# A change to a kernel

A Trainium2 kernel in raw Bass. Each change is traced through the code before it is run; then its result is given, and at the end why.

## The inputs

From the reference program:

~~~python
kernel_name = 'mk_seq_preln_d2_jaxref_r8_4c7b14'
~~~

The reference program's inputs, by name, type and shape:

~~~text
L0_attn_z: float32 [4, 1024, 128]
L0_attn_W_qkv: float32 [384, 128]
L0_ffn_w_gate: float32 [352, 128]
L0_ffn_w_up: float32 [352, 128]
L0_ffn_w_down: float32 [128, 352]
L1_attn_w_qkv: float32 [384, 128]
L1_attn_w_out: float32 [128, 128]
L1_attn_b_out: float32 [128]
L1_ffn_router_w: float32 [128, 8]
L1_ffn_w1: float32 [8, 128, 512]
L1_ffn_w2: float32 [8, 512, 128]
L1_ffn_bias: float32 [1, 1, 128]
~~~

## The kernel

This version passes the check below. Parts that the changes do not touch are left out, as marked.

~~~python
from contextlib import ExitStack
import numpy as np
import concourse.bass as bass
from concourse import mybir
F32 = mybir.dt.float32
BF16 = mybir.dt.bfloat16
I32 = mybir.dt.int32
U32 = mybir.dt.uint32
ALU = mybir.AluOpType
ACT = mybir.ActivationFunctionType
AX = mybir.AxisListType
B, N, D = 4, 1024, 128
H, DH = 16, 8
P = 128
TOK = B * N
T = TOK // P
TB = N // P
CH = 512
NCH = TOK // CH
TC = CH // P
HG = 4
G = B * H // HG
VH = DH + 1
VW = 32
PARTS = 3
# ... lines 26 to 28 left out
I = 352
# ... lines 30 to 47 left out
        self.engine, self.sem, self.n = engine, sem, 0
# ... lines 49 to 52 left out
    def link(self, instruction):
        self.engine.wait_ge(self.sem, self.inc(instruction))
def bc(ap, n):
    return ap.unsqueeze(2).broadcast_to([ap.shape[0], ap.shape[1], n])
class Program:
    def __init__(self, nc, ctx):
        self.nc, self.ctx = nc, ctx
        self.X = ctx.enter_context(nc.sbuf_tensor("X", [P, T, D], F32))
        self.stats = ctx.enter_context(nc.sbuf_tensor("stats", [P, T, 6], F32))
# ... lines 62 to 64 left out
        self.qs = nc.dram_tensor("q_parts", [PARTS, B * D, N], BF16, kind="Internal").ap()
        self.ks = nc.dram_tensor("k_parts", [PARTS, B * D, N], BF16, kind="Internal").ap()
# ... lines 67 to 69 left out
        self.made = [nc.dram_tensor(f"tokens_made{k}", [TOK, D], F32, kind="Internal").ap() for k in range(2)]
class FfnWeights:
    def __init__(self, p, c):
        nc = p.nc
        def sb(name, shape):
            return c.enter_context(nc.sbuf_tensor(name, shape, F32))
# ... lines 76 to 88 left out
    def load(self, sp, w_gate, w_up, w_down):
        sp.dma_start(self.rawd[:, :], w_down).then_inc(self.s_w, 16)
        for k, w in enumerate((w_gate, w_up)):
            sp.dma_start(self.raw[:, 3 * k:3 * k + 2, :], w[0:2 * P, :].rearrange("(t q) d -> q t d", q=P)).then_inc(self.s_w, 16)
        sp.wait_ge(self.s_z, 2)
        for k, w in enumerate((w_gate, w_up)):
            sp.dma_start(self.raw[0:FC[2][1], 3 * k + 2, :], w[2 * P:I, :]).then_inc(self.s_w, 16)
# ... lines 96 to 102 left out
    def quantise_some(self, dve, u):
# ... lines 104 to 108 left out
        part, i = (u - 2) // 5, (u - 2) % 5
        if part > 1:
            return
        ch = self.steps
# ... lines 113 to 175 left out
def norm_sqrt(act, sem, at, rstd, s_std):
    act.wait_ge(sem, at)
    act.activation(rstd[:, :], rstd[:, :], ACT.Sqrt).then_inc(s_std, 1)
def project_phase(p, w_qkv, stacks, fw):
# ... lines 180 to 182 left out
    RING = 3
    STORES = 5
    with ExitStack() as c:
        def sb(name, shape, dt=F32):
            return c.enter_context(nc.sbuf_tensor(tag + name, shape, dt))
        def sem(name):
            return c.enter_context(nc.semaphore(name))
        mv, rstd = sb("mv", [P, T, 2]), sb("rstd", [P, T])
        xn, xt = sb("xn", [P, T, D]), sb("xt", [P, TOK])
        raw, w = sb("raw", [P, 3, D]), sb("w", [P, 3, D])
        rest = sb("rest", [P, RING, CH])
        part = [sb(f"part{i}", [P, PARTS, CH], BF16) for i in range(STORES - 1)] + [fw.spare]
# ... lines 195 to 199 left out
        s_p0, s_rest, s_p1, s_p2 = sem("part0_made"), sem("rest_made"), sem("part1_made"), sem("part2_made")
        s_w, s_wt, s_wk = sem("weights_loaded"), sem("weights_turned"), sem("weights_kept")
        s_vk = sem("values_kept")
        s_st = [sem(f"parts_stored{i}") for i in range(STORES)]
        block = c.enter_context(nc.Block())
        dst = [p.qs, p.ks]
        units = [(ci, k) for ci in range(NCH) for k in range(kinds)]
# ... lines 207 to 213 left out
        use = {what: n for n, what in enumerate(order)}
        @block.tensor
        def _(pe):
# ... lines 217 to 220 left out
            def bank(u):
                if u >= 2:
                    pe.wait_ge(s_tk, u - 1)
                return psT[u % 2]
# ... lines 225 to 232 left out
            for ci in range(NCH):
                if ci + 1 < NCH:
                    turn(ci + 1)
                pe.wait_ge(s_tk, use["x", ci] + 1)
                rhs = xt[:, ci * CH:(ci + 1) * CH]
                for k in range(kinds):
                    u = ci * kinds + k
                    if u >= RING:
                        pe.wait_ge(s_rest, u - RING + 1)
# ... lines 242 to 248 left out
        def _(act):
            act.wait_ge(s_wt, 1)
            by_kind = psQ[0][:, 0:3 * D].rearrange("p (a h c d) -> p c a d h", a=HG, c=3, d=DH)
            for k in range(2):
                act.activation(w[:, k, :].rearrange("p (a d h) -> p a d h", a=HG, d=DH), by_kind[:, k, :, :, :],
                               ACT.Copy).then_inc(s_wk, 1)
            act.activation(w[:, 2, :].rearrange("p (h d) -> p h d", d=DH),
                           psQ[0][:, 0:3 * D].rearrange("p (h c d) -> p c h d", c=3, d=DH)[:, 2, :, :],
                           ACT.Copy).then_inc(s_wk, 1)
            norm_sqrt(act, s_d, NORM_AT, rstd, s_std)
            def keep_inputs(ci):
                act.wait_ge(s_t, use["x", ci] + 1)
                act.activation(xt[:, ci * CH:(ci + 1) * CH], psT[use["x", ci] % 2][:, :], ACT.Copy).then_inc(s_tk, 1)
            def keep_values(ci):
                act.wait_ge(s_t, use["v", ci] + 1)
                b, at = ci * CH // N, ci * CH % N // P
                act.activation(stacks.values[:, b * HG:(b + 1) * HG, at:at + TC, :].rearrange("p g t w -> p t g w"),
                               psT[use["v", ci] % 2][:, :].rearrange("p (t g w) -> p t g w", t=TC, g=HG),
                               ACT.Copy).then_inc(s_tk, 1)
                if ci == N // CH - 1:
                    act.wait_ge(s_tk, use["v", ci] + 1)
                    act.sem_inc(s_vk, 1)
            def second_part(u):
                act.wait_ge(s_rest, u + 1)
                act.activation(part[u % STORES][:, 1, :], rest[:, u % RING, :], ACT.Copy).then_inc(s_p1, 1)
            keep_inputs(0)
            for u, (ci, k) in enumerate(units):
                if k == 0 and ci + 1 < NCH:
                    keep_inputs(ci + 1)
                if u >= STORES:
                    act.wait_ge(s_st[u % STORES], 16 * (u // STORES))
                act.wait_ge(s_q, u + 1)
                act.activation(part[u % STORES][:, 0, :], psQ[u % RING][:, :], ACT.Copy).then_inc(s_p0, 1)
# ... lines 282 to 287 left out
        def _(dve):
            ch = Chain(dve, s_d)
            norm_steps(p, dve, ch, mv, rstd, xn, s_std)
            def take_rest(u):
                dve.wait_ge(s_p0, u + 1)
                if u >= RING:
                    dve.wait_ge(s_p2, u - RING + 1)
                dve.tensor_tensor(rest[:, u % RING, :], psQ[u % RING][:, :], part[u % STORES][:, 0, :], ALU.subtract).then_inc(s_rest, 1)
# ... lines 296 to 301 left out
        def _(pool):
            stacks.clear(pool)
            for u in range(U):
                pool.wait_ge(s_p1, u + 1)
# ... lines 306 to 308 left out
            pool.wait_ge(stacks.s_clear, stacks.CLEARS)
# ... lines 310 to 312 left out
        def _(sp):
# ... lines 314 to 318 left out
            for u, (ci, k) in enumerate(units):
                b, at = ci * CH // N, ci * CH % N
                sp.wait_ge(s_p2, u + 1)
                sp.dma_start(dst[k][:, b * D:(b + 1) * D, at:at + CH].rearrange("j p n -> p j n"),
                             part[u % STORES][:, :, :]).then_inc(s_st[u % STORES], 16)
                if u >= AFTER:
                    if u == AFTER:
                        for i in range(STORES):
                            sp.wait_ge(s_st[i], 16 * len(range(i, u + 1, STORES)))
                        sp.wait_ge(stacks.s_clear, stacks.CLEARS)
                    for to, src, s_ld in first_group[:SHARE]:
                        sp.dma_start(to, src).then_inc(s_ld, 16)
                    del first_group[:SHARE]
            for i in range(STORES):
                sp.wait_ge(s_st[i], 16 * len(range(i, U, STORES)))
class Values:
    def __init__(self, p, c, tag, values):
# ... lines 336 to 338 left out
        self.s_clear = c.enter_context(nc.semaphore(tag + "cleared"))
# ... lines 340 to 343 left out
class Plain(Values):
    CLEARS = 6
    SETS = 3
    def __init__(self, p, c, values):
        super().__init__(p, c, "plain_", values)
        nc = p.nc
        self.sources = (p.qs, p.ks)
        self.tops = [[c.enter_context(nc.sbuf_tensor(f"plain_top{n}_{i}", [P, HG // 2, N], BF16))
                      for i in range(self.SETS)] for n in range(2)]
        self.rest = [[c.enter_context(nc.sbuf_tensor(f"plain_rest{n}_{i}", [P, HG // 2, N], BF16))
# ... lines 354 to 358 left out
    def clear(self, pool):
        for i in range(2):
            pool.memset(self.rest[0][i][:, :, :].bitcast(F32), 0.0).then_inc(self.s_clear, 1)
            pool.memset(self.rest[1][i][:, :, :], 1.0).then_inc(self.s_clear, 1)
            pool.memset(self.v[i][:, :, :, :], 1.0).then_inc(self.s_clear, 1)
# ... lines 364 to 387 left out
    def first_copies(self):
        return [(to, src, self.s_lt[0]) for to, src in self.top_copies(0)] + [
            (to, src, self.s_lr[0]) for to, src in self.rest_copies(0)]
    def load_tops(self, sp, g):
        for to, src in self.top_copies(g):
            sp.dma_start(to, src).then_inc(self.s_lt[g % self.SETS], 16)
    def load_rests(self, sp, g):
        for to, src in self.rest_copies(g):
            sp.dma_start(to, src).then_inc(self.s_lr[g % 2], 16)
class Rotary(Values):
    def __init__(self, p, c):
        super().__init__(p, c, "rotary_", None)
        nc = p.nc
        self.sources = (p.qs, p.ks, p.qr, p.kr)
        self.stacks = [[c.enter_context(nc.sbuf_tensor(f"rotary_stack{n}_{i}", [P, HG, N], BF16)) for i in range(2)]
                       for n in range(len(self.sources))]
        self.s_ld = [c.enter_context(nc.semaphore(f"stacks_loaded{i}")) for i in range(2)]
        self.CLEARS = 2 * (len(self.sources) + 1)
        self.LOAD = 16 * PARTS * len(self.sources)
    def clear(self, pool):
        for i in range(2):
            for stack in self.stacks:
                pool.memset(stack[i][:, :, :].bitcast(F32), 0.0).then_inc(self.s_clear, 1)
            pool.memset(self.v[i][:, :, :, :], 1.0).then_inc(self.s_clear, 1)
    def copies(self, st, g):
        todo = []
        for n, (stack, src) in enumerate(zip(self.stacks, self.sources)):
            rows = src.rearrange("a (g d h) n -> a g d (h n)", h=HG, d=DH)
            for i in range(PARTS):
                to = stack[st][i * PARTS * DH:(i + 1) * PARTS * DH, :, :].rearrange("r h n -> r (h n)")
                if n % 2:
                    todo.append((to, rows[:, g, :, :].rearrange("a d n -> d a n")))
                else:
# ... lines 421 to 427 stand in the diff
    HALVES = 2 * TB
    UNITS = HALVES * HG
    PAIRS = HG // 2 * TB * 2
    LEAD = 6
    RING = 3
# ... lines 433 to 435 left out
    (tq, tk), (xq, xk), v = stacks.tops, stacks.rest, stacks.v
# ... lines 437 to 449 left out
    use = {x: n for n, x in enumerate(order)}
    with ExitStack() as c:
        def sb(name, shape, dt=F32):
            return c.enter_context(nc.sbuf_tensor(name, shape, dt))
        def sem(name):
            return c.enter_context(nc.semaphore(name))
# ... lines 456 to 477 left out
        def _(pe):
# ... lines 479 to 515 left out
            def av(g, half, part):
                n = g * HALVES + half
                cq, j = half // TB, half % TB
                if part == 0:
                    if half == 0:
                        pe.wait_ge(stacks.s_v, g + 1)
# ... lines 522 to 531 left out
            def tops_of(g):
                pe.wait_ge(stacks.s_lt[g % 3], stacks.TOP_LOAD * (g // 3 + 1))
            def exp_group(g):
                pe.wait_ge(stacks.s_lr[g % 2], stacks.REST_LOAD * (g // 2 + 1))
                pe.wait_ge(s_sh, (g + 1) * (16 * PARTS))
# ... lines 537 to 549 left out
            def earlier(g, half, part):
# ... lines 551 to 575 left out
        def _(act):
            def keep(g, cq):
                act.wait_ge(s_av, g * HALVES + (cq + 1) * TB)
                if cq == 0 and g >= 2:
                    act.wait_ge(s_m, use["merge", g - 2, 0] + 1)
                act.activation(O[g % 2][:, cq * CH:(cq + 1) * CH], psO[:, :], ACT.Copy).then_inc(s_ev, 1)
# ... lines 582 to 597 left out
        def _(dve):
            dve.memset(psO[:, :], 0.0).then_inc(s_oz, 1)
            def reduce_pair(g, m):
# ... lines 601 to 607 left out
                if m == PAIRS - 1:
                    dve.wait_ge(s_r, n + 1)
                    if g:
                        dve.wait_ge(s_m, use["turn", g - 1, 0] + 1)
                    dve.tensor_reduce(nm[:, :], mh[g % 2][:, :, :, :, :].rearrange("p e h t k -> p (e h t) k"), AX.X,
                                      ALU.max, negate=True).then_inc(s_mc, 1)
            def shift_parts(g):
                n = use["turn", g, 0]
                dve.wait_ge(s_m, n + 1)
                if g:
                    dve.wait_ge(s_sh, g * (16 * PARTS))
# ... lines 619 to 691 left out
    at, free = {}, 0
    for i, num in enumerate(NUMS):
        kind, n, h = num
# ... lines 695 to 702 left out
    ch.link(dve.tensor_reduce(amax, v, AX.X, ALU.max, apply_absolute_value=True))
# ... lines 704 to 715 left out
def paced(tasks, banks, kept, patient=()):
    left, done, order = list(tasks), {}, []
    names = {t[0] for t in left}
    vector, bank, now = 0.0, [0.0] * banks, 0.0
    while left:
        best = None
        for t in left:
# ... lines 723 to 734 left out
            if best is None or key < best[0]:
                best = (key, begin, at, t)
        _, begin, at, t = best
        label, kind, cost, needs, first = t
# ... lines 739 to 743 left out
        if kind in ("slot", "vector"):
            vector = end
        if kind == "slot":
            bank[bank.index(min(bank))] = end + 0.5
# ... lines 748 to 756 left out
def middle_tasks(n, U):
    tasks = [(("norm", n, "f"), "vector", 3.8, [("s", n - 1, 1, 1), ("v", n - 1, 1)], 0.0)]
    for c in range(2):
        tasks.append((("apply", n, "f", c), "vector", 1.4, [("norm", n, "f")], 0.0))
        tasks.append((("round_x", n, c), "vector", 5.0, [("apply", n, "f", c)], 0.0))
        tasks.append((("x", n, c), "slot", 0.7, [("round_x", n, c)], 0.0))
    for t in range(TB):
# ... lines 764 to 770 stand in the diff
        for t in range(c * TC, (c + 1) * TC):
# ... lines 772 to 786 stand in the diff
    first = (n * HG - 1) * U + 1.0 if n else 0.0
    tasks.append((("load", n), "other", 0.5, last, first))
    return tasks
def merge_tasks(g, first):
    return [(("m", g, half), "slot", 0.9, [("m", g, half - 1), ("fy", g // HG - 1, half)], first) for half in range(2)]
def choice_tasks(b, first):
    tasks = []
    for c in range(2):
        tasks.append((("fy", b, c), "slot", 0.7, [("m", b * HG + HG - 1, c), ("fo", b, c - 1)], first))
        tasks.append((("fo", b, c), "slot", 0.7, [("fy", b, c)], first))
        tasks.append((("stats_out", b, c), "vector", 1.8, [("fo", b, c)], first))
    tasks.append((("norm", b, "r"), "vector", 3.8, [("stats_out", b, 0), ("stats_out", b, 1), ("ps", b - 1)], first))
    for c in range(2):
        tasks.append((("apply", b, "r", c), "vector", 1.4, [("norm", b, "r")], first))
    for c in range(2):
        tasks.append((("rt", b, c), "slot", 0.7, [("apply", b, "r", c), ("l", b, c - 1)], first))
        tasks.append((("l", b, c), "slot", 0.2, [("rt", b, c)], first))
    tasks.append((("top", b), "vector", 0.5, [("l", b, 0), ("l", b, 1)], first))
    tasks.append((("choice_exp", b), "other", 2.5, [("top", b)], first))
    tasks.append((("choose", b), "vector", 8.0, [("choice_exp", b)], first))
    tasks.append((("ps", b), "slot", 3.0, [("choose", b)], first))
    earlier = [("ps", b)]
    for k, i in [(k, i) for k in range(2 if b < B - 1 else 1) for i in range(TB)]:
        tasks.append((("send", b, k, i), "other", 3.0 if b < B - 1 else 0.2, earlier, first))
        earlier = [("send", b, k, i)]
    return tasks
# ... lines 813 to 815 left out
def late_phase(p, fw, stacks, send, slots, experts, s_sent, rotary, w_qkv, w_out, b_out, router):
# ... lines 817 to 824 left out
    EX, STORES, HTS = 2, 3, TC
    LOAD, v, s_ld = stacks.LOAD, stacks.v, stacks.s_ld
    after = {max(u for u, x in sums.items() if x == ("lone", cq, 0)) + 1: cq for cq in range(2)}
    kept = sorted(g * U + u for g in range(G) for u in after)
    merge_at = max(after) - U + 2.0
    tasks, patient = [], set()
# ... lines 831 to 842 left out
    use, bank_of, earlier = {}, [], []
    for i, plan in enumerate(plans):
        n0 = len(bank_of)
        for _, label in plan:
# ... lines 847 to 853 left out
    by_act, kept_at, counts = set(), {}, {"dve": 0, "act": 0}
    for label, k in use.items():
# ... lines 856 to 858 left out
        engine = "act" if act_keeps else "dve"
        counts[engine] += 1
        kept_at[label] = (engine, counts[engine])
    slot_label = list(use)
    lead_kept = {e: max(kept_at[x][1] for x in slot_label[:LEAD_SLOTS] if kept_at[x][0] == e) for e in ("act", "dve")}
    rows_at, units, hq_at = {}, [], {}
    for plan in plans:
        for _, label in plan:
            if label[0] == "round_x":
                rows_at["x", label[1], label[2]] = len(rows_at) + 1
            if label[0] == "apply" and label[2] != "f":
                rows_at["px" if label[2] == "p" else "rt", label[1], label[3]] = len(rows_at) + 1
            if label[0] in ("a", "s"):
                units.append(label)
            if label[0] == "round_h":
                hq_at[label[1:]] = len(hq_at) + 1
    unit_at = {x: i for i, x in enumerate(units)}
    with ExitStack() as c:
        def sb(name, shape, dt=F32):
            return c.enter_context(nc.sbuf_tensor(name, shape, dt))
        def sem(name):
            return c.enter_context(nc.semaphore(name))
# ... lines 881 to 894 left out
        rest = area[:, 2 * CH:4 * CH].rearrange("p (b n) -> p b n", b=2)
        PART = PARTS * CH // 2
        part = [x.bitcast(BF16).rearrange("p (j n) -> p j n", j=PARTS) for x in (
            area[:, 4 * CH:4 * CH + PART], ht_area[:, 0:PART], ht_area[:, PART:2 * PART])]
        w = sb("l_w", [P, 5, D])
# ... lines 900 to 906 stand in the diff
        top, total = sb("r_top", [P, TB]), sb("r_total", [P, TB])
        lg, e = sb("r_logits", [P, TB, E]), sb("r_ex", [P, TB, E])
        best, which = sb("r_best", [P, TB, 8]), sb("r_which", [P, TB, 8], U32)
        whichf = sb("r_whichf", [P, 2, TB])
        hot, before = sb("r_hot", [P, 2, TB, E]), sb("r_before", [P, 2, TB, E])
        taken, pos, full = sb("r_taken", [P, 2, E]), sb("r_pos", [P, 2, TB]), sb("r_full", [P, 2, TB])
        psS = [c.enter_context(nc.psum_tensor(f"cpsS{i}", [P, 2, CH], F32)) for i in range(3)]
        psO = c.enter_context(nc.psum_tensor("cpsO", [P, CH], F32))
        psB = c.enter_context(nc.psum_tensor("cpsB", [P, CH], F32))
        banks = [psB[:, :]] + [psS[i][:, j, :] for i in range(3) for j in range(2)]
        raw = y[:, 0:4, :]
# ... lines 918 to 923 stand in the diff
        s_w, s_tab, s_wt, s_wk = sem("weights_loaded"), sem("tables_loaded"), sem("weights_turned"), sem("weights_kept")
        s_s, s_e = sem("cscores_made"), sem("cexps_done")
        s_av, s_ev, s_oz = sem("chunks_summed"), sem("csums_kept"), sem("psO_cleared")
        s_zm, s_zs = sem("zeros_made"), sem("zeros_stored")
        block = c.enter_context(nc.Block())
        KEPT = 12
        def bank(label):
            return banks[bank_of[use[label]]]
        def wait_kept(engine, label):
            by, count = kept_at[label]
            engine.wait_ge(s_ka if by == "act" else s_kd, count)
        def wait_read(engine, label):
            engine.wait_ge(s_f, use[label] + 1)
# ... lines 937 to 939 left out
        def _(pe):
            begun = set()
            def part_of(g, cq, j, h, out):
                a = first_column(cq, j)
                kr, qr = stacks.stacks[3][g % 2], stacks.stacks[2][g % 2]
# ... lines 945 to 973 left out
            def chunk_sum(g, kind, x, chunk):
# ... lines 975 to 981 left out
                if (kind, x, chunk) == ("wide", 0, 0):
                    pe.wait_ge(stacks.s_v, g + 1)
# ... lines 984 to 999 left out
            def fill(label):
# ... lines 1001 to 1005 left out
                if earlier[use[whole]] is not None and whole not in begun:
                    wait_kept(pe, slot_label[earlier[use[whole]]])
# ... lines 1008 to 1028 left out
                elif kind in ("a", "s"):
                    cc, k = label[2:]
                    wait_kept(pe, ("px", n, cc))
                    ins = pe.matmul(to[:, :], w[:, k if kind == "a" else 3 + k, :], xt[:, cc * CH:(cc + 1) * CH],
                                    start=True, stop=True)
                elif kind == "v":
                    wait_kept(pe, ("px", n, label[2]))
# ... lines 1036 to 1062 left out
                ins.then_inc(s_f, 1)
# ... lines 1064 to 1080 left out
            pe.wait_ge(s_kd, lead_kept["dve"])
# ... lines 1082 to 1101 left out
        def _(act):
            def keep_weights():
                act.wait_ge(s_wt, 1)
                act.activation(wd[:, 0:2, :], banks[1][:, 0:2 * P].rearrange("p (c d) -> p c d", c=2), ACT.Copy).then_inc(s_wk, 1)
                last = FC[2][1]
                act.activation(wd[0:last, 2, :], banks[1][0:last, 2 * P:3 * P], ACT.Copy).then_inc(s_wk, 1)
                for k in range(2):
                    act.wait_ge(s_wt, k + 2)
                    act.activation(wg[:, k, :], banks[2 + k][:, 0:I], ACT.Copy).then_inc(s_wk, 1)
                act.wait_ge(s_wt, 4)
                for k in range(2):
                    src = banks[4][:, k * D:(k + 1) * D]
                    act.activation(w[:, k, :].rearrange("p (a d h) -> p a d h", a=HG, d=DH),
                                   src.rearrange("p (a h d) -> p a d h", a=HG, d=DH), ACT.Copy).then_inc(s_wk, 1)
                    src = src.rearrange("p (a h x two) -> p two a x h", a=HG, two=2, x=DH // 2)
                    to = w[:, 3 + k, :].rearrange("p (a x two h) -> p two a x h", a=HG, two=2, x=DH // 2)
                    for i in range(2):
# ... lines 1119 to 1129 stand in the diff
                elif label in by_act:
                    act.wait_ge(s_f, use[label] + 1)
                    if kind in ("x", "px"):
                        cc = label[2]
                        if kind == "px":
                            wait_read(act, ("u", n, cc * TC + TC - 1))
                        act.activation(xt[:, cc * CH:(cc + 1) * CH], bank(label), ACT.Copy).then_inc(s_ka, 1)
                    elif kind == "g":
                        act.activation(gate[:, label[2], :], bank(label)[:, 0:I], ACT.Silu).then_inc(s_ka, 1)
                    else:
# ... lines 1140 to 1142 left out
                        act.activation(ht[:, t % HTS, :, :], bank(label)[:, 0:3 * P].rearrange("p (c d) -> p c d", c=3),
                                       ACT.Copy).then_inc(s_ka, 1)
# ... lines 1145 to 1177 left out
                work(label)
            for _, label in plans[2]:
                work(label)
        @block.vector
# ... lines 1182 to 1190 stand in the diff
                for i, t in enumerate(ts):
                    ch.inc(dve.bn_aggr(mv[:, i, :], p.stats[:, t, :]))
                dve.wait_ge(s_d, ch.n)
                ch.link(dve.tensor_scalar(ve[:, :], mv[:, :, 1], EPS, None, ALU.add))
                ch.link(dve.tensor_scalar(rstd[:, :].bitcast(I32), ve[:, :].bitcast(I32), -0.5, RSQRT_BITS, ALU.mult, ALU.add))
                ch.link(dve.tensor_scalar(ve[:, :], ve[:, :], -0.5, None, ALU.mult))
                for _ in range(3):
                    ch.link(dve.tensor_tensor(tmp[:, :], rstd[:, :], rstd[:, :], ALU.mult))
                    ch.link(dve.tensor_tensor(tmp[:, :], tmp[:, :], ve[:, :], ALU.mult))
                    ch.link(dve.scalar_tensor_tensor(rstd[:, :], tmp[:, :], 1.5, rstd[:, :], ALU.add, ALU.mult))
            def apply(n, kind, cc):
                mv, rstd = means[kind == "r"], stds[kind == "r"]
# ... lines 1203 to 1209 left out
                if kind == "f" and n:
                    wait_read(dve, ("px", n - 1, cc))
                for i in range(cc * TC, (cc + 1) * TC):
                    to = send[:, n % 2, i, 0:D] if kind == "r" else xn[:, i, :]
                    ins = dve.tensor_scalar(to, p.X[:, n * TB + i, :], mv[:, i, 0:1], rstd[:, i:i + 1], ALU.subtract, ALU.mult)
# ... lines 1215 to 1233 left out
            def round_hidden(n, i):
                after_last_round()
                dve.wait_ge(s_kd, max(kept_at["u", n, 2 * i][1], kept_at["u", n, 2 * i + 1][1]))
# ... lines 1237 to 1240 left out
            def add_rows(n, cc, label):
                xs = p.X[:, n * TB + cc * TC:n * TB + (cc + 1) * TC, :].rearrange("p t d -> p (t d)")
                dve.tensor_tensor(xs, xs, bank(label), ALU.add).then_inc(s_kd, 1)
            def stats_of(n, cc):
                for t in tiles_of(n, cc):
# ... lines 1246 to 1263 stand in the diff
                dve.wait_ge(s_tab, 32)
                ch.link(dve.tensor_tensor(rot[:, :], bank(label), tab[:, 0, at:at + CH], ALU.mult))
                two_parts(unit_at[label], bank(label), kept_at[label][1])
            def turned_unit(label):
                n, cc, k = label[1:]
                at = cc * CH
                dve.tensor_tensor(rot2[:, :], bank(label), tab[:, 1, at:at + CH], ALU.mult).then_inc(s_kd, 1)
                dve.wait_ge(s_kd, kept_at[label][1])
                ch.link(dve.tensor_tensor(rot[:, :], rot[:, :], rot2[:, :], ALU.add))
                two_parts(unit_at[label], rot[:, :], None)
            def merge(label):
                g, half = label[1:]
                b, hg = g // HG, g % HG
                if half == 0:
                    dve.wait_ge(s_e, (g + 1) * U)
                    if g:
                        dve.wait_ge(s_kd, kept_at["m", g - 1, 1][1])
# ... lines 1281 to 1285 left out
                dve.wait_ge(s_f, use[label] + 1)
                r = rd[:, half * TC * HG:(half + 1) * TC * HG].rearrange("p (t h) -> p t h", h=HG).unsqueeze(3).broadcast_to(
                    [P, TC, HG, DH])
                src = bank(label).rearrange("p (t h w) -> p t h w", t=TC, w=VW)[:, :, :, 0:DH]
                to = y[:, half * TC:(half + 1) * TC, hg * HG * DH:(hg + 1) * HG * DH].rearrange("p t (h d) -> p t h d", d=DH)
                dve.tensor_tensor(to, src, r, ALU.mult).then_inc(s_kd, 1)
                if hg == HG - 1:
                    dve.wait_ge(s_kd, kept_at[label][1])
                    dve.engine_nop().then_inc(s_y, 1)
            def stats_out(b, cc):
                dve.wait_ge(s_kd, kept_at["fo", b, cc][1])
# ... lines 1297 to 1300 left out
            def shift_logits(b):
                dve.wait_ge(s_kd, kept_at["l", b, 1][1])
# ... lines 1303 to 1329 left out
            def make_slots(label):
                b = label[1]
                dve.wait_ge(s_f, use[label] + 1)
                flat = hot[:, :, :, :].rearrange("p k t e -> p (k t e)")
                dve.tensor_tensor(flat, bank(label)[:, 0:2 * TB * E], flat, ALU.mult).then_inc(s_kd, 1)
                dve.wait_ge(s_kd, kept_at[label][1])
# ... lines 1336 to 1338 left out
                ch.link(dve.tensor_scalar(whichf[:, 1, :], whichf[:, 1, :], float(CAP), float(E * CAP), ALU.mult, ALU.add))
                ch.link(dve.tensor_tensor(pos[:, :, :], pos[:, :, :], full[:, :, :], ALU.add))
                ch.link(dve.tensor_tensor(pos[:, :, :], pos[:, :, :], whichf[:, :, :], ALU.add))
                dve.tensor_copy(slots[:, :, b * TB:(b + 1) * TB], pos[:, :, :]).then_inc(s_slot, 1)
# ... lines 1343 to 1349 stand in the diff
                    round_rows(n, label[2])
                elif kind == "round_h":
                    round_hidden(n, label[2])
                elif kind == "stats":
                    dve.wait_ge(s_kd, kept_at["d", n, label[2]][1])
                    stats_of(n, label[2])
                elif kind == "stats_out":
                    stats_out(n, label[2])
                elif kind == "top":
                    shift_logits(n)
                elif kind == "choose":
                    choose(n)
                elif kind == "m":
                    merge(label)
                elif kind == "ps":
                    make_slots(label)
                elif kind in SLOT_KINDS and label not in by_act:
                    dve.wait_ge(s_f, use[label] + 1)
                    cc = label[2]
                    if kind in ("x", "px"):
                        if kind == "px":
# ... lines 1371 to 1374 left out
                        dve.tensor_copy(xt[:, cc * CH:(cc + 1) * CH], bank(label)).then_inc(s_kd, 1)
                    elif kind == "g":
                        if cc == 0:
                            for i in range(STORES):
                                dve.wait_ge(s_st[i], 16 * len(range(i, 8 * n, STORES)))
                        dve.tensor_copy(gate[:, cc, :], bank(label)[:, 0:I]).then_inc(s_kd, 1)
                    elif kind == "u":
# ... lines 1382 to 1385 left out
                        dve.tensor_tensor(gate[:, cc, :], gate[:, cc, :], bank(label)[:, 0:I], ALU.mult).then_inc(s_kd, 1)
                    elif kind == "h":
                        if cc >= TC:
                            wait_read(dve, ("d", n, 0))
                        dve.tensor_copy(ht[:, cc % HTS, :, :], bank(label)[:, 0:3 * P].rearrange("p (c d) -> p c d", c=3)
                                        ).then_inc(s_kd, 1)
# ... lines 1392 to 1397 left out
                    elif kind == "v":
                        if n >= 2:
                            dve.wait_ge(stacks.s_v, HG * (n - 1))
                        at = (n % 2) * HG
                        dve.tensor_copy(values[:, at:at + HG, cc * TC:(cc + 1) * TC, :].rearrange("p g t w -> p t g w"),
                                        bank(label).rearrange("p (t g w) -> p t g w", t=TC, g=HG)).then_inc(s_kd, 1)
                        if cc == 1:
                            dve.wait_ge(s_kd, kept_at[label][1])
                            dve.engine_nop().then_inc(s_vk, 1)
                    elif kind in ("fy", "rt"):
# ... lines 1408 to 1410 left out
                        dve.tensor_copy(to[:, :], bank(label)).then_inc(s_kd, 1)
                    else:
                        dve.tensor_copy(lg[:, cc * TC:(cc + 1) * TC, :].rearrange("p t e -> p (t e)"),
                                        bank(label)[:, 0:TC * E]).then_inc(s_kd, 1)
# ... lines 1415 to 1439 left out
        def _(pool):
# ... lines 1441 to 1460 left out
            def fill_values(g):
# ... lines 1462 to 1465 left out
                pool.tensor_copy(v[g % 2][:, :, :, 0:DH], values[:, g % (2 * HG), :, :].rearrange(
                    "p t (h d) -> p t h d", d=DH)).then_inc(stacks.s_v, 1)
            def work(label):
                kind, n = label[:2]
                if kind in ("a", "s"):
                    u = unit_at[label]
                    pool.wait_ge(s_p1, u + 1)
# ... lines 1473 to 1504 left out
        def _(sp):
            sp.dma_start(raw[:, 0:3, :], w_qkv.rearrange("(t p) d -> p t d", p=P)).then_inc(s_w, 16)
            sp.dma_start(raw[:, 3, :], w_out).then_inc(s_w, 16)
            sp.dma_start(bias[:, :], b_out.unsqueeze(0).broadcast_to([P, D])).then_inc(s_w, 16)
            sp.dma_start(rw[:, :], router).then_inc(s_w, 16)
# ... lines 1510 to 1515 stand in the diff
                    cc, k = label[2:]
                    u = unit_at[label]
                    to = dst[k if kind == "a" else 2 + k]
# ... lines 1519 to 1535 stand in the diff
            for g in range(G):
                for u in range(U):
                    if u == 1 and g == G - 1:
                        sp.wait_ge(s_s, g * U)
                        experts.load(sp)
                    if u == 1 and (g + 1) % HG and g:
                        sp.wait_ge(s_s, g * U)
                        stacks.load(sp, (g + 1) % 2, g + 1)
# ... lines 1544 to 1547 left out
class ExpertWeights:
    def __init__(self, p, c, stacks, w1, w2):
        homes = [stacks.stacks[n][0][:, :, :].rearrange("p h n -> p (h n)").bitcast(F32) for n in range(4)]
# ... lines 1551 to 1556 left out
    def load(self, sp):
        for e in range(E):
            half, at = e // self.half, e % self.half
            sp.dma_start(self.a[half][:, at, :], self.w1[e, :, :]).then_inc(self.s_we, 16)
            sp.dma_start(self.w[half][:, at, :, :], self.w2[e, :, :].rearrange("(f q) d -> q f d", q=P)).then_inc(self.s_we, 16)
# ... lines 1562 to 1565 left out
def expert_phase(p, send, slots, experts, s_sent, bias, out):
# ... lines 1567 to 1570 left out
    with ExitStack() as c:
        def sb(name, shape, dt=F32):
            return c.enter_context(nc.sbuf_tensor(name, shape, dt))
        def sem(name):
            return c.enter_context(nc.semaphore(name))
# ... lines 1576 to 1605 left out
        def _(sp):
# ... lines 1607 to 1624 left out
            for k in range(2):
                all_scattered(k)
                mv = p.made[k].rearrange("(t p) d -> p t d", p=P)
                for b in range(B):
                    if k:
                        sp.wait_ge(s_x, b + 2)
                    sp.dma_start(back[:, b * TB:(b + 1) * TB, :], mv[:, b * TB:(b + 1) * TB, :]).then_inc(s_bk[b], 16)
# ... lines 1632 to 1714 left out
def build(nc, ins, outs):
    (z, w_qkv0, w_gate, w_up, w_down, w_qkv1, w_out, b_out, router, w1, w2, bias, cos, sin) = ins
    with ExitStack() as ctx:
        p = Program(nc, ctx)
        s_sent = [[ctx.enter_context(nc.semaphore(f"choice{k}_sent{i}")) for i in range(2)] for k in range(2)]
        with ExitStack() as c0:
            stacks = Rotary(p, c0)
# ... lines 1722 to 1728 left out
            send = c0.enter_context(nc.sbuf_tensor("sent_rows", [P, 2, TB, ROW], F32))
# ... lines 1730 to 1750 left out
    ins = [nc.dram_tensor(n, a.shape, mybir.dt.from_np(a.dtype), kind="ExternalInput").ap() for n, a in arrays.items()]
# ... lines 1752 to 1755 left out
~~~

## The check

Each version is built for the chip and then run in the instruction-level simulator with its race detector on. The run must end, and the outputs must be finite and agree with the reference within bounds. A version can fail by a data race, a semaphore race, a deadlock, NaN or inf, wrong values, a read of memory that it has not written, or a refusal by the build. The simulator fills memory that was never written with NaN and refuses most reads of bytes that still belong to an earlier tile.

## Change 1, to the kernel above

~~~diff
--- before.py
+++ after.py
@@ -421,7 +421,10 @@
                     todo.append((to, rows[i, g, :, :].unsqueeze(1).broadcast_to([DH, PARTS, HG * N])))
         return todo
     def load(self, sp, st, g):
-        for dst, src in self.copies(st, g):
+        for n in range(len(self.sources)):
+            self.load_one(sp, st, g, n)
+    def load_one(self, sp, st, g, n):
+        for dst, src in self.copies(st, g)[n * PARTS:(n + 1) * PARTS]:
             sp.dma_start(dst, src).then_inc(self.s_ld[st], 16)
 def softmax_phase(p, stacks, rotary, fw):
     nc = p.nc
@@ -764,7 +767,7 @@
         tasks.append((("g", n, t), "slot", 0.5, [("x", n, t // TC)], 0.0))
     tasks.append((("silu", n), "other", 6.0, [("g", n, t) for t in range(TB)], 0.0))
     for t in range(TB):
-        tasks.append((("u", n, t), "slot", 0.5, [("silu", n)], 0.0))
+        tasks.append((("u", n, t), "slot", 0.5, [("silu", n)] if n else [("g", n, t)], 0.0))
         if t % 2:
             tasks.append((("round_h", n, t // 2), "vector", 7.0, [("u", n, t), ("u", n, t - 1)], 0.0))
     for c in range(2):
@@ -772,15 +775,18 @@
             tasks.append((("h", n, t), "slot", 0.55, [("round_h", n, t // 2), ("d", n, c - 1)], 0.0))
         tasks.append((("d", n, c), "slot", 0.7, [("h", n, t) for t in range(c * TC, (c + 1) * TC)], 0.0))
         tasks.append((("stats", n, c), "vector", 1.2, [("d", n, c)], 0.0))
-    tasks.append((("norm", n, "p"), "vector", 3.8, [("stats", n, 0), ("stats", n, 1)], 0.0))
+    if n:
+        tasks.append((("norm", n, "p"), "vector", 3.8, [("stats", n, 0), ("stats", n, 1)], 0.0))
     for c in range(2):
-        tasks.append((("apply", n, "p", c), "vector", 1.4, [("norm", n, "p")], 0.0))
+        if n == 0:
+            tasks.append((("norm", n, "p", c), "vector", 3.3, [("stats", n, c)], 0.0))
+        tasks.append((("apply", n, "p", c), "vector", 1.4, [("norm", n, "p") if n else ("norm", n, "p", c)], 0.0))
         tasks.append((("px", n, c), "slot", 0.7, [("apply", n, "p", c)], 0.0))
-    earlier = []
+    earlier = [("d", n, 1)]
     for c in range(2):
         for k in range(2):
-            tasks.append((("a", n, c, k), "slot", 2.5, [("px", n, c)] + earlier, 0.0))
-            tasks.append((("s", n, c, k), "slot", 3.0, [("a", n, c, k)], 0.0))
+            tasks.append((("a", n, c, k), "slot", 2.5 if n else 1.5, [("px", n, c)] + earlier, 0.0))
+            tasks.append((("s", n, c, k), "slot", 3.0 if n else 2.6, [("a", n, c, k)], 0.0))
             earlier = [("s", n, c, k)]
         tasks.append((("v", n, c), "slot", 0.7, [("px", n, c)], 0.0))
     last = [("s", n, c, k) for c in range(2) for k in range(2)] + [("v", n, c) for c in range(2)]
@@ -900,7 +906,7 @@
         y, yt, rt = sb("l_y", [P, TB, D]), sb("l_yt", [P, CH]), sb("l_rt", [P, CH])
         wo, bias, rw = sb("l_wo", [P, D]), sb("l_bias", [P, D]), sb("l_router", [P, E])
         means, stds = [sb(f"l_mv{i}", [P, TB, 2]) for i in range(2)], [sb(f"l_rstd{i}", [P, TB]) for i in range(2)]
-        ve, tmp = sb("l_ve", [P, TB]), sb("l_tmp", [P, TB])
+        l_ve, l_tmp = sb("l_ve", [P, TB]), sb("l_tmp", [P, TB])
         rd = sb("l_rden", [P, NDEN])
         tri, ones = sb("r_tri", [P, P]), sb("r_ones", [P, P])
         ids_i, ids = sb("r_ids_i", [P, E], I32), sb("r_ids", [P, E])
@@ -918,6 +924,7 @@
         s_f, s_kd, s_ka = sem("banks_filled"), sem("banks_kept_by_dve"), sem("banks_kept_by_act")
         s_d, s_rows, s_si, s_hq = sem("dve_steps"), sem("rows_ready"), sem("gates_made"), sem("hidden_quantised")
         s_y, s_p1, s_p2 = sem("quotients_ready"), sem("part1_made"), sem("part2_made")
+        s_p0, s_rest = sem("part0_made"), sem("rests_made")
         s_st = [sem(f"parts_stored{i}") for i in range(STORES)]
         s_vk, s_sub, s_ex = sem("values_kept"), sem("logits_shifted"), sem("choice_exps_done")
         s_hot, s_slot, s_c, s_who = sem("choices_made"), sem("slots_made"), sem("constants_made"), sem("token_numbers_made")
@@ -1119,11 +1126,28 @@
                         act.activation(to[:, i, :, :, :], src[:, 1 - i, :, :, :], ACT.Copy).then_inc(s_wk, 1)
                 act.activation(w[:, 2, :], banks[4][:, 2 * D:3 * D], ACT.Copy).then_inc(s_wk, 1)
                 act.activation(wo[:, :], banks[4][:, 3 * D:4 * D], ACT.Copy).then_inc(s_wk, 1)
+            def part0(label):
+                u = unit_at[label]
+                act.wait_ge(s_f, use[label] + 1)
+                if u >= STORES:
+                    act.wait_ge(s_st[u % STORES], 16 * (u // STORES))
+                act.activation(part[u % STORES][:, 0, :], bank(label), ACT.Copy).then_inc(s_p0, 1)
             def work(label):
                 kind, n = label[:2]
                 if kind == "silu" and n:
                     wait_kept(act, ("g", n, TB - 1))
                     act.activation(gate[:, :, :], gate[:, :, :], ACT.Silu).then_inc(s_si, 1)
+                elif kind in ("a", "s") and n == 0:
+                    u = unit_at[label]
+                    if u == 0:
+                        part0(units[0])
+                    if kind == "a":
+                        act.wait_ge(s_kd, kept_at[label][1])
+                    else:
+                        if u + 1 < 8:
+                            part0(units[u + 1])
+                        act.wait_ge(s_rest, u // 2 + 1)
+                    act.activation(part[u % STORES][:, 1, :], rest[:, u % 2, :], ACT.Copy).then_inc(s_p1, 1)
                 elif kind == "choice_exp":
                     act.wait_ge(s_sub, n + 1)
                     act.activation(e[:, :, :], e[:, :, :], ACT.Exp).then_inc(s_ex, 1)
@@ -1182,9 +1206,10 @@
         def _(dve):
             ch = Chain(dve, s_d)
             applied, rounded = [], []
-            def norm(n, kind):
-                ts = range(n * TB, (n + 1) * TB)
-                mv, rstd = means[kind == "r"], stds[kind == "r"]
+            def norm(n, kind, tiles=slice(0, TB)):
+                ts = range(n * TB, (n + 1) * TB)[tiles]
+                mv, rstd = means[kind == "r"][:, tiles, :], stds[kind == "r"][:, tiles]
+                ve, tmp = l_ve[:, tiles], l_tmp[:, tiles]
                 if applied:
                     dve.wait_ge(s_rows, len(applied))
                 dve.wait_ge(s_d, ch.n)
@@ -1246,18 +1271,25 @@
                     ch.inc(dve.bn_stats(p.stats[:, t, :], p.X[:, t, :]))
             def two_parts(u, src, release):
                 at = part[u % STORES]
-                if u >= STORES:
-                    dve.wait_ge(s_st[u % STORES], 16 * (u // STORES))
                 if u >= 2:
                     dve.wait_ge(s_p2, u - 1)
-                ch.link(dve.tensor_copy(at[:, 0, :], src))
+                if u < 8 and release is not None:
+                    dve.wait_ge(s_p0, u // 2 + 1)
+                else:
+                    if u >= STORES:
+                        dve.wait_ge(s_st[u % STORES], 16 * (u // STORES))
+                    ch.link(dve.tensor_copy(at[:, 0, :], src))
                 ins = dve.tensor_tensor(rest[:, u % 2, :], src, at[:, 0, :], ALU.subtract)
-                if release is None:
+                if release is not None:
+                    ins.then_inc(s_kd, 1)
+                elif u < 8:
+                    ins.then_inc(s_rest, 1)
+                else:
                     ch.link(ins)
-                else:
-                    ins.then_inc(s_kd, 1)
-                    dve.wait_ge(s_kd, release)
-                dve.tensor_copy(at[:, 1, :], rest[:, u % 2, :]).then_inc(s_p1, 1)
+                if u >= 8:
+                    if release is not None:
+                        dve.wait_ge(s_kd, release)
+                    dve.tensor_copy(at[:, 1, :], rest[:, u % 2, :]).then_inc(s_p1, 1)
             def plain_unit(label):
                 n, cc, k = label[1:]
                 at = cc * CH
@@ -1343,7 +1375,7 @@
             def work(label):
                 kind, n = label[:2]
                 if kind == "norm":
-                    norm(n, label[2])
+                    norm(n, label[2], *[slice(cc * TC, (cc + 1) * TC) for cc in label[3:]])
                 elif kind == "apply":
                     apply(n, label[2], label[3])
                 elif kind == "round_x":
@@ -1510,6 +1542,12 @@
             sp.dma_start(tab[:, 0, :], rotary[0]).then_inc(s_tab, 16)
             sp.dma_start(tab[:, 1, :], rotary[1]).then_inc(s_tab, 16)
             dst = [p.qs, p.ks, p.qr, p.kr]
+            def first_stack(u):
+                sp.wait_ge(stacks.s_clear, stacks.CLEARS)
+                for x in (u - 4, u):
+                    sp.wait_ge(s_st[x % STORES], 16 * (x // STORES + 1))
+                kind, _, _, k = units[u]
+                stacks.load_one(sp, 0, 0, k if kind == "a" else 2 + k)
             def work(label):
                 kind, n = label[:2]
                 if kind in ("a", "s"):
@@ -1519,17 +1557,18 @@
                     sp.wait_ge(s_p2, u + 1)
                     sp.dma_start(to[:, n * D:(n + 1) * D, cc * CH:(cc + 1) * CH].rearrange("j p n -> p j n"),
                                  part[u % STORES]).then_inc(s_st[u % STORES], 16)
+                    if 4 < u < 8:
+                        first_stack(u - 1)
                 elif kind == "load":
                     U1 = 8 * (n + 1)
                     for i in range(STORES):
                         sp.wait_ge(s_st[i], 16 * len(range(i, U1, STORES)))
                     if n == 0:
-                        sp.wait_ge(stacks.s_clear, stacks.CLEARS)
+                        first_stack(7)
+                        stacks.load(sp, 1, 1)
                     else:
                         sp.wait_ge(s_s, (n * HG - 1) * U)
-                    stacks.load(sp, n * HG % 2, n * HG)
-                    if n == 0:
-                        stacks.load(sp, 1, 1)
+                        stacks.load(sp, n * HG % 2, n * HG)
             for _, label in plans[0]:
                 work(label)
             todo = list(plans[1])
~~~

### Trace

1. Hunks in order.
 - `Rotary.load` is split into `load_one(sp, st, g, n)` over slices of `copies` (stacks, `s_ld`).
 - `middle_tasks` changes: `u` of n=0 depends on `g`; `norm p` of n=0 splits in two labels; `a` gains `("d", n, 1)`; costs change.
 - `ve, tmp` become `l_ve, l_tmp`.
 - New semaphores `s_p0`, `s_rest`.
 - ACT gains `part0` and an n=0 branch for `a`/`s` (bank of `a`, `part`, `rest`).
 - `norm` takes a tile slice.
 - `two_parts` gives copies to ACT for u < 8 and drops waits on `s_st`, `s_kd` and the link of the subtract.
 - DVE `work` passes the slice.
 - SP gains `first_stack` and loads slot 0 source by source.

2. `load_one`: `copies` appends PARTS = 3 entries per source, so `[n*3:(n+1)*3]` covers 12 copies for four sources. The total on `s_ld[0]` is 12·16 = 192, equal to `LOAD = 16 * PARTS * 4`. The size and the count agree.

3. Unit order for n=0. The chain `earlier` gives u0=a00, u1=s00, u2=a01, u3=s01, u4=a10, u5=s10, u6=a11, u7=s11. `first_stack(4..7)` picks sources 0, 2, 1, 3. Units u-4 and u are the two column halves of one source, so each stack load reads only rows covered by both waits.

4. SP waits with STORES = 3. `first_stack(4)`, called after store 5 is issued, waits `s_st[0] >= 16` and `s_st[1] >= 32`. On `s_st[0]` stores 0 and 3 are issued; could store 3's partial increments meet 16? Store 3 follows `s_p2 >= 4`, hence the DVE copy of unit 3, which waited `s_st[0] >= 16`. Store 0 is therefore complete already. `first_stack(5)` needs `s_st[1] >= 16`, settled before `part0` of unit 4, and `s_st[2] >= 32`, the full count of stores 2 and 5. `first_stack(6)` needs `s_st[2] >= 16`, settled, and `s_st[0] >= 48`, the full count of 0, 3, 6. `first_stack(7)` comes after all stores. No semaphore race here. `sp.wait_ge(stacks.s_clear, stacks.CLEARS)` guards the memsets each time.

5. Early ACT writes into `part`. Slots 1 and 2 lie in `ht_area`. With the split norm, `px(0,0)` may precede `d(0,1)`, which reads `ht`. The new dependency `("d", n, 1)` places `a(0,0,0)` after `d(0,1)` in PE order. Matmuls complete in program order, and `part0` waits `s_f` of `a`, so the reads of `ht` have ended. The definition of `area` is left out; its length use, 4·512+768 = 2816, equals 8·352, and `g` waits for stores at cc = 0, which fits an alias with `gate`. The `h` fills also precede `d(0,1)`.

6. Split norm. Slices `0:4` and `4:8` of `means`, `stds`, `l_ve`, `l_tmp` keep shape [P,4], and `ts` is sliced equally. `apply` still reads the full arrays with absolute index i. `px(0,0)` overwrites `xt` chunk 0 only after `u(0,3)` has been read. The half norms touch disjoint columns. The `u` wait on `gate` is among left-out lines 1382 to 1385, so nothing is settled on that detail.

7. Counts for ACT. `part0` runs for u = 0, then from s units 1, 3, 5 for 2, 4, 6: `s_p0` reaches 1, 2, 3, 4. DVE waits `u // 2 + 1` = 1, 2, 3, 4 for u = 0, 2, 4, 6. `s_rest` rises at u = 1, 3, 5, 7 and ACT waits 1, 2, 3, 4. At u=1 ACT calls `part0(units[2])` before waiting `s_rest >= 1`. Could this deadlock? The DVE subtract of unit 1 needs nothing from unit 2, and PE fill 2 needs a bank, not ACT's part 1 of unit 1. At u=3, `part0(4)` waits `s_st[1] >= 16`, store 1, which needs `s_p1 >= 2`, issued by ACT earlier. At u=5, `part0(6)` waits `s_st[0] >= 32`, store 3, whose part 1 ACT has issued at u=3. No cycle appears.

8. `rest` slots: for u=2 DVE waits `s_p2 >= 1` before overwriting slot 0. Pool's step for unit 0 follows `s_p1 >= 1`, hence ACT's read. The reuse is ordered. At u=8, `s_p2 >= 7` covers unit 6.

9. The bank of an `a` unit. `part0` has `act.wait_ge(s_f, use[label] + 1)` and then reads `bank(label)`. On DVE, `plain_unit` opens with `dve.wait_ge(s_tab, 32)` and `tensor_tensor(rot[:, :], bank(label), tab[:, 0, at:at + CH], ALU.mult)`. No wait stands between entry to `plain_unit` and this read except the tables. `dve.wait_ge(s_p0, u // 2 + 1)` comes later, inside `two_parts`. Does anything order the two reads? For u=0 ACT waits only `s_f` (u < 3), DVE has no wait on `s_p0` yet, and ACT has no wait on DVE's multiply. The two engines may read the same bank and all four quadrants at once. The Trainium skill's page "PSUM — Partial Sum Buffer" says ScalarE read against VectorE read on one bank and quadrant raises `PSUM_COLLISION`, with wrong data in the readers. By contrast `take_rest` in `project_phase` waits `s_p0` before touching `psQ`. This suspicion stays open as an unordered bank access. The later release to PE is sound, because the counted subtract follows `s_p0`.

10. `rot` reuse. For s units the subtract reads `src = rot`. Before, `release is None` led to `ch.link(ins)`, so DVE waited for it. Now u < 8 gives `ins.then_inc(s_rest, 1)` and no DVE wait. After unit 3 the next unit, u=4, writes `rot` by its multiply. Waits on the way are `s_f` of unit 4 and `s_tab`; neither follows from the subtract of unit 3, since the bank of `s` was released at the `rot2` multiply. The wait `s_p2 >= u - 1` at u=5, which covers it, comes after the write. The same pair recurs for 5→6; between units 1 and 2 DVE does `v(0,1)`, whose wait on `s_kd` covers the subtract of unit 1. Neighbouring code guards such write-after-read on DVE: `merge` waits `kept_at["m", g - 1, 1]` before rewriting `rd`, and `norm` waits `s_rows`. DVE issues in order, and its drain usually holds the next start, so values are likely to survive. The Trainium skill states stale data for read-after-write and does not say that write-after-read is unsafe. A race detector that asks for a semaphore would report it.

11. Values: ACT Copy to BF16 and fp32 subtraction match the project phase, and `at[:, 1, :]` is written once per unit, by ACT below 8 and by DVE from 8. Engines and memories are legal: ACT reads PSUM and writes SBUF.

12. Weighing. Counts, stack loads and store waits hold. Two accesses lost or lack an order: ACT's `part0` read against DVE's `rot` multiply on one PSUM bank from u=0, and the `rot` rewrite after an unlinked subtract from u=4. The first is met earliest and is a bank conflict by the stated hardware rule. Whether the detector reports read against read is uncertain, and so is the in-order pair. The forecast is a data race, with sizeable room for a pass.

Verdict before the run: it fails with a data race (chance of passing: 45 in 100).

### Result

The version failed with a data race.

~~~text
PsumBankConflict: PSUM bank conflict (core 0): DVE READ(cpsS0) and the earlier Activation READ(cpsS0) both use PSUM bank 0, partitions 0-31, and nothing orders them: the earlier instruction is Activation instruction #1140 and engine DVE is only synchronized with Activation instructions through #1139.
Prior Instruction I-17330 : ACT Activation wait:S[banks_filled]>=30 out=[dt.bfloat16@ffn_area_set+4096:[[5632, 128], [1, 512]]] in=[dt.float32@cpsS0_set:[[1024, 128], [1, 512]], 0, 1, 0] func=ActivationFunctionType.Copy  update:S[part0_made]++1
Current Instruction I-19865 : DVE TensorTensor wait:S[tables_loaded]>=32 out=[dt.float32@ffn_area_set:[[2816, 128], [1, 512]]] in=[dt.float32@cpsS0_set:[[1024, 128], [1, 512]], dt.float32@l_tab_set:[[2048, 128], [1, 512]]] op=AluOpType.mult  update:S[dve_steps]++1
~~~

## Trying a fix

Step 9 found this: Activation #1140 is `part0` reading unit 0's bank for `part0_made`, and the TensorTensor waiting only `tables_loaded` >= 32 is the `rot` multiply. That multiply needs the `s_p0` wait. Step 10's unlinked reads of `rot` need an `s_rest` wait there too.

~~~diff
--- before.py
+++ after.py
@@ -1295,4 +1295,9 @@
                 at = cc * CH
                 dve.wait_ge(s_tab, 32)
+                u = unit_at[label]
+                if u < 8:
+                    dve.wait_ge(s_p0, u // 2 + 1)
+                if u:
+                    dve.wait_ge(s_rest, min(u // 2, 4))
                 ch.link(dve.tensor_tensor(rot[:, :], bank(label), tab[:, 0, at:at + CH], ALU.mult))
                 two_parts(unit_at[label], bank(label), kept_at[label][1])
~~~

For units 0, 2, 4 and 6 the multiply now follows the ACT read of its bank, at counts 1 to 4 of `s_p0`. Before each rewrite of `rot`, `s_rest` has reached 1, 2, 3 and from unit 8 on 4, the number of earlier unlinked subtracts. ACT never waits for the multiply itself, only for the subtract that already followed `s_p0`, so no new cycle arises. The remaining risk is a second fault in left-out lines or the changed plan order. Chance of passing: 82 in 100.

The patched version passed the check.

The patched version was not run on a chip. The patch cures the bank conflict and gives up the overlap of ACT's part 0 copy with DVE's first multiply. The `s_rest` wait went in with it, and no run tested either wait alone, so "need an `s_rest` wait" is not proven. The `s_p0` wait left in `two_parts` now repeats the earlier one and could go.

## Why change 1 failed

The deciding rule is in the message and on the Trainium skill's page "PSUM — Partial Sum Buffer": two engines on one bank and quadrant need an order, reads included, even where no byte changes. By that page a chip is harmed if the two reads overlap: it reports the collision, and colliding readers mostly get wrong data.

Before the change DVE itself made part 0 of each `a` unit, so its reads of the bank by the multiply, the copy and the subtract all stood in one engine's queue.

The trace in hindsight. Step 9 decided it. The result settles step 12's doubt "Whether the detector reports read against read is uncertain": it does. Step 6 is false in one detail: "`means`, `stds`, `l_ve`, `l_tmp` keep shape [P,4]"; the slice of `means` is [P,4,2]. The recounts of steps 2, 4, 7 and 8 hold. Step 10's `rot` question is not settled by the message, and the patched version adds a wait for it, so no run shows that pair failing alone. Step 5's alias of `area` with `gate` was an inference over left-out lines, and step 6 left the `gate` wait open for the same reason.

To carry over. When a copy out of a PSUM bank moves to another engine, find every access to that bank and quadrant that stays on the old engine, and check that each is ordered against the copy, before it or after it, and not only the read that uses the copy. Here the first of them is the `rot` multiply, and the handover wait stood after it.
